# A change to a kernel

A Trainium2 kernel in raw Bass. Each change is traced through the code before it is run; then its result is given, and at the end why.

## The inputs

From the reference program:

~~~python
kernel_name = 'mk_conv_seq_d4_conv_nhwc256_r4_2fbc25'
~~~

The reference program's inputs, by name, type and shape:

~~~text
x: float32 [8, 16, 16, 64]
L0_conv_wq: float32 [64, 8]
L0_conv_bq: float32 [8]
L0_conv_wk: float32 [64, 8]
L0_conv_bk: float32 [8]
L0_conv_wv: float32 [64, 64]
L0_conv_bv: float32 [64]
L1_conv_gn_scale: float32 [64]
L1_conv_gn_bias: float32 [64]
L1_conv_Wq: float32 [64, 64]
L1_conv_bq: float32 [64]
L1_conv_Wk: float32 [64, 64]
L1_conv_bk: float32 [64]
L1_conv_Wv: float32 [64, 64]
L1_conv_bv: float32 [64]
L1_conv_Wo: float32 [64, 64]
L1_conv_bo: float32 [64]
L2_conv_in_proj_w: float32 [192, 64]
L2_conv_in_proj_b: float32 [192]
L2_conv_out_w: float32 [64, 64]
L2_conv_out_b: float32 [64]
L2_conv_w1: float32 [256, 64]
L2_conv_b1: float32 [256]
L2_conv_w2: float32 [64, 256]
L2_conv_b2: float32 [64]
L2_conv_g1: float32 [64]
L2_conv_beta1: float32 [64]
L2_conv_g2: float32 [64]
L2_conv_beta2: float32 [64]
L3_conv_w1: float32 [1, 1, 64, 128]
L3_conv_b1: float32 [128]
L3_conv_g1: float32 [128]
L3_conv_be1: float32 [128]
L3_conv_m1: float32 [128]
L3_conv_v1: float32 [128]
L3_conv_w2: float32 [3, 3, 4, 128]
L3_conv_b2: float32 [128]
L3_conv_g2: float32 [128]
L3_conv_be2: float32 [128]
L3_conv_m2: float32 [128]
L3_conv_v2: float32 [128]
L3_conv_w3: float32 [1, 1, 128, 64]
L3_conv_b3: float32 [64]
~~~

## The kernel

This version passes the check below. Parts that the changes do not touch are left out, as marked.

~~~python
from contextlib import ExitStack
import concourse.bass as bass
from concourse import mybir
F32 = mybir.dt.float32
F32R = mybir.dt.float32r
ALU = mybir.AluOpType
ACT = mybir.ActivationFunctionType
AX = mybir.AxisListType
IMAGES, SIDE, CH = 8, 16, 64
TOK = SIDE * SIDE
PAIRS = IMAGES // 2
GROUPS = PAIRS // 2
BLK = TOK // 128
RC = CH // 8
HEADS, HD = 8, 8
# ... lines 16 to 18 left out
PAD = SIDE + 2
HEX_RUNS = [[(-1, 0), (0, 0), (1, 0)], [(0, -1), (0, 1)], [(1, -1), (-1, 1)]]
NB = sum(len(run) for run in HEX_RUNS)
EPS_GN, EPS_LN, EPS_BN = 1e-6, 1e-5, 1e-3
# ... lines 23 to 30 left out
COL["in_proj_b"] = len(COL)
COL["L2_conv_b1"] = len(COL) + 2
COLS = COL["L2_conv_b1"] + FH
STRIPS, CONV_BLOCKS = 4, CM // 32
# ... lines 35 to 41 stand in the diff
def pack_width(pack):
    return sum(n for _, n in PACKS[pack])
def build(nc, t, out):
    ctx = ExitStack()
    with ctx:
        def sb(name, *shape):
            return ctx.enter_context(nc.sbuf_tensor(name, list(shape), F32))
        def sem(name):
            return ctx.enter_context(nc.semaphore(name))
        low = [ctx.enter_context(nc.psum_tensor(f"bank{i}", [128, 512], F32)) for i in range(6)]
        duo = ctx.enter_context(nc.psum_tensor("duo", [128, 1024], F32))
        bank = [b[:, :] for b in low] + [duo[:, 0:512], duo[:, 512:1024]]
        S_BANK = bank[0:3]
        T_BANK = bank[3:5]
        O_BANK = bank[5]
        W_BANK = bank[6:8]
        CAST_BANKS = [(bank[0], bank[1]), (bank[2], bank[3])]
        D_BANK = bank[4:6]
        head_cast = sb("head_cast", 128, 2 * PAIRS, 128)
# ... lines 61 to 66 stand in the diff
        for p, parts in PACKS.items():
            at = 0
            for name, n in parts:
                table[name] = packed[p][:, at:at + n]
                at += n
        vcol, ident, centre = table["vcol"], table["ident"], table["centre"]
        inT = table["inT_bd"].rearrange("p (k m) -> p k m", k=3)
# ... lines 74 to 77 left out
        wvo1 = sb("wvo1", 128, 128)
# ... lines 79 to 81 left out
        qb8 = sb("qb8", 128, 1)
# ... lines 83 to 92 left out
        probT = sb("probT", 128, 4, BLK, TOK)
        nmax = sb("nmax", 128, 2 * IMAGES, BLK)
        rsum = sb("rsum", 128, 2 * IMAGES, BLK)
        rrec = sb("rrec", 128, 2 * IMAGES, BLK)
# ... lines 97 to 109 stand in the diff
        v1 = sb("v1", 128, PAIRS * BLK, 128)
        zT = sb("zT", 128, PAIRS, TOK)
        q2 = sb("q2", 128, PAIRS, TOK)
# ... lines 113 to 123 stand in the diff
        lnv = sb("lnv", 128, 2, 512)
        rstd = sb("rstd", 128, 2, 512)
        xhat = sb("xhat", 128, 2, 512)
        x1 = sb("x1", 128, GROUPS, 512)
# ... lines 128 to 131 left out
        x3 = sq
        fin = sb("fin", 128, GROUPS, 512)
        x_in = [sem(f"x_in{j}") for j in range(PAIRS)]
        tables_in = {p: sem(f"{p}_in") for p in PACKS}
# ... lines 136 to 141 stand in the diff
        prep_ps = sem("prep_ps")
        prep_sb = sem("prep_sb")
        qk0_ps, q0_sb = sem("qk0_ps"), sem("q0_sb")
        kz0_act, kz0_dve = sem("kz0_act"), sem("kz0_dve")
        v0_ps, v0_sb = sem("v0_ps"), sem("v0_sb")
        scores_ps = sem("scores_ps")
        max_ready = sem("max_ready")
        exp_done = sem("exp_done")
        norm_done = sem("norm_done")
        probT_ps, probT_sb = sem("probT_ps"), sem("probT_sb")
        pv_ps = sem("pv_ps")
        attn_out = sem("attn_out")
        stats_sb, gstats_ps, gstats_sb = sem("stats_sb"), sem("gstats_ps"), sem("gstats_sb")
        gvar_ready, grs_ready = sem("gvar_ready"), sem("grs_ready")
        h_ready = sem("h_ready")
        qkv1_ps, q1_sb, k1_sb, v1_sb = sem("qkv1_ps"), sem("q1_sb"), sem("k1_sb"), sem("v1_sb")
        kv2_border = sem("kv2_border")
# ... lines 159 to 165 stand in the diff
        lnv_sb, rstd_sb = sem("lnv_sb"), sem("rstd_sb")
        xhat_sb, ln_out = sem("xhat_sb"), sem("ln_out")
        ff_ps, ff_act, ff_dve = sem("ff_ps"), sem("ff_act"), sem("ff_dve")
        c1_ps, c1_sb, c2_ps, c2_sb = sem("c1_ps"), sem("c1_sb"), sem("c2_ps"), sem("c2_sb")
        shift_dve, shift_pool = sem("shift_dve"), sem("shift_pool")
        bn_ready = sem("bn_ready")
        c3_ps, fin_sb = sem("c3_ps"), sem("fin_sb")
        def col(name, k=0):
            r = COL[name] + k
            return vcol[:, r:r + 1]
        def hexview(buf, j, run, rows=SIDE, row0=0):
            (q0, r0), (q1_, r1_) = run[0], run[1]
            step = (r1_ - r0) * PAD + (q1_ - q0)
            base = buf[:, j, 1 + r0 + row0:1 + r0 + row0 + rows, 1 + q0:1 + q0 + SIDE]
            a = [list(x) for x in base.ap]
            return bass.AP(tensor=base.tensor, offset=base.offset,
                           ap=[a[0], [step, len(run)]] + a[1:])
        def rep(ap, n):
            a = [list(x) for x in ap.ap]
# ... lines 185 to 192 stand in the diff
            d, f = (slice(1, SIDE), slice(0, SIDE - 1)) if s == 0 else (slice(0, SIDE - 1), slice(1, SIDE))
            return engine.tensor_copy(strips[32 * s:32 * s + 32, c % 2, r, :, 1:1 + SIDE, d],
                                      strips[32:64, c % 2, r, :, 1:1 + SIDE, f])
        @block.sync
        def _(sp):
# ... lines 198 to 206 left out
            sp.wait_ge(stored, 16 * GROUPS)
        @block.gpsimd
        def _(pool):
            g = nc.gpsimd
            g.memset(flat(kz0[:, :, :]), 0.0).then_inc(zeroed, 1)
            g.memset(flat(kz1[:, :, :]), 0.0).then_inc(zeroed, 1)
            g.memset(strips[:, :, :, :, :, :].rearrange("p a b c d e -> p (a b c d e)"), 0.0)\
                .then_inc(zeroed, 1)
            g.memset(flat(head_cast[:, :, :]), 0.0).then_inc(pool_step, 1)
# ... lines 216 to 222 stand in the diff
                .then_inc(consts, 1)
            pool.wait_ge(tables_in["p0"], 16)
            for buf, k in ((k2, 1), (v2, 2)):
                for h in range(GROUPS):
                    g.tensor_scalar(buf[:, 2 * h:2 * h + 2, :, :].rearrange("p a b c -> p (a b c)"),
# ... lines 228 to 247 stand in the diff
                                avprod[:, j % 2, 1:NB - 1:2, :], ALU.add).then_inc(avsum_sb, 1)
            for c in range(4):
                pool.wait_ge(c1_sb, CONV_BLOCKS * (c + 1))
                shift(g, c, 3, 0)
                shift(g, c, 3, 2).then_inc(shift_pool, 1)
        @block.scalar
        def _(act):
# ... lines 255 to 258 left out
            s.activation(qb8[:, :], col("L1_conv_bq"), ACT.Copy, scale=CH ** -0.5).then_inc(qb8_ready, 1)
            act.wait_ge(zeroed, 1)
            for gr in range(GROUPS):
                act.wait_ge(qk0_ps, gr + 1)
                qb, kb, _ = L0_BANKS[gr]
                s.activation(q0[:, gr, :], qb[:, 0:TOK], ACT.Relu, bias=col("L0_conv_bq")).then_inc(q0_sb, 1)
                for n in range(2):
                    h = slice(32 * n, 32 * n + 32)
                    s.activation(kz0[h, 4 * gr + n, :], kb[h, 0:TOK], ACT.Relu,
                                 bias=col("L0_conv_bk")[h]).then_inc(kz0_act, 1)
            def exps(n):
                act.wait_ge(max_ready, n + 1)
                if n >= 3:
                    act.wait_ge(norm_done, BLK * (n - 2))
                for b in range(BLK):
                    s.activation(prob[:, n % 3, b, :], S_BANK[n % 3][:, b * TOK:(b + 1) * TOK], ACT.Exp,
                                 bias=nmax[:, n, b:b + 1], accum_out=rsum[:, n, b:b + 1]).then_inc(exp_done, 1)
            def copy_probT(n):
                act.wait_ge(probT_ps, n + 1)
# ... lines 278 to 318 stand in the diff
                else:
                    act.wait_ge(d_ps, n - 1)
                    act.wait_ge(var_ps, n - 1)
                s.activation(sq[:, n % 2, :], D_BANK[n % 2], ACT.Square, bias=cb[:, n // 2:n // 2 + 1])\
                    .then_inc(sq_sb, 1)
            def inverse_std(n):
                act.wait_ge(var_ps, n + 1)
                s.activation(lnv[:, n % 2, :], bank[6], ACT.Ln, bias=epsln[:, :]).then_inc(lnv_sb, 1)
# ... lines 327 to 329 left out
                s.activation(rstd[:, n % 2, :], lnv[:, n % 2, :], ACT.Exp, scale=-0.5).then_inc(rstd_sb, 1)
            def relu_ff(gr):
                for h in range(FH):
                    m = 4 * gr + 2 * h
                    act.wait_ge(ff_ps, m + 1)
                    s.activation(ffh[:, gr, h, 0, :], bank[m % 4], ACT.Relu,
                                 bias=col("L2_conv_b1", h)).then_inc(ff_act, 1)
            def conv1_out(c):
# ... lines 338 to 343 left out
                for r in range(CONV_BLOCKS):
                    h = slice(32 * r, 32 * r + 32)
                    s.activation(strips[32:64, c % 2, r, :, 1:1 + SIDE, :],
                                 bank[c][h, :].rearrange("p (j a b) -> p j a b", j=2, b=SIDE),
                                 ACT.Relu, bias=bnsh[h, 0:1], scale=bninv[h, 0:1]).then_inc(c1_sb, 1)
# ... lines 349 to 371 left out
        def _(dve):
            v = nc.vector
            step = [0]
            def done(ins):
                step[0] += 1
                ins.then_inc(dve_step, 1)
                dve.wait_ge(dve_step, step[0])
            dve.wait_ge(tables_in["p0"], 16)
            dve.wait_ge(zeroed, 1)
            for gr in range(GROUPS):
                dve.wait_ge(qk0_ps, gr + 1)
                for n in range(2, 4):
                    h = slice(32 * n, 32 * n + 32)
                    v.tensor_scalar(kz0[h, 4 * gr + n, :], L0_BANKS[gr][1][h, 0:TOK],
                                    col("L0_conv_bk")[h], 0.0, ALU.add, ALU.max).then_inc(kz0_dve, 1)
                dve.wait_ge(v0_ps, gr + 1)
                v.tensor_copy(flat(v0[:, 4 * gr:4 * gr + 4, :]), L0_BANKS[gr][2]).then_inc(v0_sb, 1)
            def maxes(n):
                dve.wait_ge(scores_ps, n + 1)
                v.tensor_reduce(nmax[:, n, :], S_BANK[n % 3].rearrange("p (b m) -> p b m", b=BLK),
                                AX.X, ALU.max, negate=True).then_inc(max_ready, 1)
            def normalise(n):
                dve.wait_ge(exp_done, BLK * (n + 1))
# ... lines 395 to 397 left out
                for b in range(BLK):
                    v.tensor_scalar(probn[:, n % 2, b, :], prob[:, n % 3, b, :], rrec[:, n, b:b + 1], None,
                                    ALU.mult).then_inc(norm_done, 1)
            def residual(p):
                j = p % PAIRS
                dve.wait_ge(pv_ps, p + 1)
# ... lines 404 to 445 stand in the diff
                v.tensor_copy(wvo1[:, :], W_BANK[0][:, 0:128])
                v.tensor_copy(outc[:, :], W_BANK[0][:, 128:256])
                v.tensor_copy(flat(w2c[:, :, :]), W_BANK[0][:, 256:384])
                v.tensor_copy(cb[:, 0:2], W_BANK[0][:, 384:386])
                v.tensor_tensor(cb[:, 2:3], W_BANK[0][:, 386:387], col("L1_conv_bo"), ALU.add)\
                    .then_inc(prep_sb, 1)
            def batch_norm_variances():
                for k, nm in enumerate(("L3_conv_v1", "L3_conv_v2")):
                    ins = v.tensor_scalar(bnv[:, k:k + 1], col(nm), EPS_BN, None, ALU.add)
                ins.then_inc(bn_ready, 1)
            def batch_norm():
                dve.wait_ge(bn_ready, 2)
                for k, (gm, b, mn, be) in enumerate((("L3_conv_g1", "L3_conv_b1", "L3_conv_m1", "L3_conv_be1"),
                                                     ("L3_conv_g2", "L3_conv_b2", "L3_conv_m2", "L3_conv_be2"))):
                    v.tensor_tensor(bnv[:, k:k + 1], col(b), col(mn), ALU.subtract)
                    done(v.tensor_tensor(bninv[:, k:k + 1], bnr[:, k:k + 1], col(gm), ALU.mult))
                    ins = v.scalar_tensor_tensor(out=bnsh[:, k:k + 1], in0=bnv[:, k:k + 1],
# ... lines 463 to 538 stand in the diff
                dst, gain, shift = ((x1, "L2_conv_g1", "L2_conv_beta1") if n < 2
                                    else (x2, "L2_conv_g2", "L2_conv_beta2"))
                dve.wait_ge(rstd_sb, n + 1)
                v.scalar_tensor_tensor(out=xhat[:, gr, :], in0=D_BANK[gr], scalar=cb[:, n // 2:n // 2 + 1],
                                       in1=rstd[:, gr, :], op0=ALU.add, op1=ALU.mult).then_inc(xhat_sb, 1)
# ... lines 544 to 546 left out
            def relu_ff(gr):
                for h in range(FH):
                    m = 4 * gr + 2 * h + 1
                    dve.wait_ge(ff_ps, m + 1)
                    v.tensor_scalar(ffh[:, gr, h, 1, :], bank[m % 4], col("L2_conv_b1", h), 0.0,
                                    ALU.add, ALU.max).then_inc(ff_dve, 1)
# ... lines 553 to 577 left out
        def _(pe):
            mm = nc.tensor.matmul
            pe.wait_ge(tables_in["p0"], 16)
            for gr in range(GROUPS):
                v_bank = L0_BANKS[gr][2]
                for j in range(2):
                    pe.wait_ge(x_in[2 * gr + j], 16)
                    for n in range(2):
                        ins = mm(L0_BANKS[gr][n][64 * j:64 * j + 64, 0:TOK],
                                 table["wqk0"][:, 64 * n:64 * n + 64], xT[:, 2 * gr + j, :],
                                 start=True, stop=True)
                ins.then_inc(qk0_ps, 1)
                for j in range(2):
                    for b in range(BLK):
                        ins = mm(v_bank[:, (2 * j + b) * 128:(2 * j + b + 1) * 128],
                                 xT[:, 2 * gr + j, b * 128:b * 128 + 128], table["wv0_bd"],
                                 start=True, stop=True)
                ins.then_inc(v0_ps, 1)
            def scores(n):
                if n >= 3:
                    pe.wait_ge(exp_done, BLK * (n - 2))
                if n < IMAGES:
                    pe.wait_ge(q0_sb, n // 4 + 1)
                    pe.wait_ge(kz0_act, 2 * (n // 4 + 1))
                    pe.wait_ge(kz0_dve, 2 * (n // 4 + 1))
                    if n == 2:
                        pe.wait_ge(v0_sb, 2)
# ... lines 605 to 612 stand in the diff
                             start=True, stop=True)
                ins.then_inc(scores_ps, 1)
            def transposes(n):
                pe.wait_ge(norm_done, BLK * (n + 1))
# ... lines 617 to 622 left out
                for mb in range(BLK):
                    for b in range(BLK):
                        ins = nc.tensor.transpose(T_BANK[n % 2][:, mb * TOK + b * 128:mb * TOK + b * 128 + 128],
                                                  probn[:, n % 2, b, mb * 128:mb * 128 + 128], ident)
                ins.then_inc(probT_ps, 1)
            def attend(p):
                j = p % PAIRS
                pe.wait_ge(probT_sb, 2 * p + 2)
                if p:
                    pe.wait_ge(attn_out, p)
# ... lines 633 to 639 stand in the diff
                        ins = mm(O_BANK[64 * i:64 * i + 64, 0:TOK], val[:, 2 * j + mb, 64 * i:64 * i + 64],
                                 probT[:, (2 * p + i) % 4, mb, :], start=mb == 0, stop=mb == BLK - 1)
                ins.then_inc(pv_ps, 1)
            def prepare():
# ... lines 644 to 649 left out
                for h in range(FH):
                    mm(b[:, 256 + h * CH:256 + h * CH + CH], table["w2"][:, h * 128:h * 128 + 128],
                       centre[:, 0:CH], start=True, stop=True)
# ... lines 653 to 686 stand in the diff
                    for h in range(2):
                        for jp in range(2):
                            row = 64 * h + 32 * jp
                            ins = mm(duo[row:row + 32, k0 * 128:k1 * 128], head_sum[:, 16 - 16 * gr:48 - 16 * gr],
                                     qkprod[:, jp, k0:k1, 128 * h:128 * h + 128],
# ... lines 692 to 750 stand in the diff
                    ins = mm(o, outc[:, :], avsum[:, j % 2, k, :], start=False, stop=k == NB // 2 - 1)
                ins.then_inc(av_used, 1)
            def variance(n):
                pe.wait_ge(sq_sb, n + 1)
                if n:
                    pe.wait_ge(lnv_sb, n)
                mm(bank[6], table["mean64"], sq[:, n % 2, :], start=True, stop=True).then_inc(var_ps, 1)
            def feed_forward1(gr):
                pe.wait_ge(ln_out, gr + 1)
                for h in range(FH):
                    for i in range(2):
# ... lines 762 to 764 left out
                        mm(bank[m % 4], w1T[:, i, h, :], x1[:, gr, :], start=True, stop=True).then_inc(ff_ps, 1)
            def feed_forward2(gr):
                mm(D_BANK[gr], centre, x1[:, gr, :], start=True, stop=False)
                for h in range(FH):
                    pe.wait_ge(ff_act, 2 * gr + h + 1)
                    pe.wait_ge(ff_dve, 2 * gr + h + 1)
                    for i in range(2):
                        ins = mm(D_BANK[gr][64 * i:64 * i + 64, :], w2c[:, h, :], ffh[:, gr, h, i, :],
                                 start=False, stop=h == FH - 1)
                ins.then_inc(d_ps, 1)
            def conv1(c):
# ... lines 776 to 780 left out
                mm(bank[c], c1[:, i, :], x2[:, gr, :], start=True, stop=True).then_inc(c1_ps, 1)
            def conv2(c):
# ... lines 783 to 788 left out
                for ty in range(3):
                    for r in range(CONV_BLOCKS):
                        ins = mm(bank[7 - c % 2][32 * r:32 * r + 32, :], ctap[:, r, ty, :],
                                 strips[:, c % 2, r, :, ty:ty + SIDE, :], start=ty == 0, stop=ty == 2)
                ins.then_inc(c2_ps, 1)
            def conv3(gr):
                for i in range(2):
                    pe.wait_ge(c2_sb, 2 * gr + i + 1)
# ... lines 797 to 811 stand in the diff
            feed_forward1(1)
            variance(2)
            feed_forward2(1)
# ... lines 815 to 826 left out
def packed_inputs(inputs):
    import numpy as np
    f = {k: np.asarray(v) for k, v in inputs.items()}
    part = {name: np.zeros((128, n), np.float32) for p in PACKS.values() for name, n in p}
# ... lines 831 to 863 left out
    for r in range(CONV_BLOCKS):
        for ty in range(3):
            for tx in range(3):
                for g in range(8):
                    at = 32 * (3 * r + ty) + 4 * g
                    m = 32 * r + 4 * g
                    part["ctap"][32 * tx + 4 * g:32 * tx + 4 * g + 4, at:at + 4] = \
                        f["L3_conv_w2"][ty, tx, :, m:m + 4]
# ... lines 872 to 877 stand in the diff
    arrays = {p: np.concatenate([part[name] for name, _ in parts], axis=1) for p, parts in PACKS.items()}
    x = f["x"].reshape(PAIRS, 2, TOK, CH)
    arrays["xT"] = np.ascontiguousarray(x.transpose(1, 3, 0, 2).reshape(128, PAIRS * TOK))
# ... lines 881 to 894 left out
~~~

## The check

Each version is built for the chip and then run in the instruction-level simulator with its race detector on. The run must end, and the outputs must be finite and agree with the reference within bounds. A version can fail by a data race, a semaphore race, a deadlock, NaN or inf, wrong values, a read of memory that it has not written, or a refusal by the build. The simulator fills memory that was never written with NaN and refuses most reads of bytes that still belong to an earlier tile.

## Change 1, to the kernel above

~~~diff
--- before.py
+++ after.py
@@ -35,7 +35,7 @@
 PACKS = {
     "p0": [("wqk0", 128), ("wv0_bd", 128), ("vcol", COLS), ("ident", 128)],
     "p1": [("wq1_bd", 128), ("wk1_bd", 128), ("wv1T_bd", 128), ("wo1_bd", 128), ("pairavg", 128),
-           ("centre", 128)],
+           ("centre", 128), ("pairdiff", 128)],
     "p2": [("inT_bd", 3 * 128), ("outw_bd", 128), ("w1T", 2 * FH * 128), ("w2", DFF),
            ("mean64", 128), ("head_sum", 48), ("c1", 2 * CM), ("ctap", CONV_BLOCKS * 3 * 32), ("c3", CH)],
 }
@@ -61,6 +61,7 @@
         head_cast_r = ctx.enter_context(nc.sbuf_tensor("head_cast_r", [128, 2 * PAIRS, 128], F32R))
         epsln = sb("epsln", 128, 1)
         minus_half = sb("minus_half", 128, 4)
+        epsgn = sb("epsgn", 128, 3)
         zeros = sb("zeros", 128, 2 * PAD * PAD)
         packed = {p: sb(p, 128, pack_width(p)) for p in PACKS}
         table = {}
@@ -97,13 +98,11 @@
         yT = sb("yT", 128, PAIRS, TOK)
         bnst = sb("bnst", 128, PAIRS, 6)
         mv = sb("mv", 128, PAIRS, 2)
-        sq4 = sb("sq4", 128, PAIRS)
-        gmv = sb("gmv", 128, PAIRS, 2)
+        gmv = sb("gmv", 128, PAIRS, 3)
         gvar = sb("gvar", 128, PAIRS)
         grs = sb("grs", 128, PAIRS)
         gsc = sb("gsc", 128, PAIRS)
         gbi = sb("gbi", 128, PAIRS)
-        gtmp = sb("gtmp", 128, PAIRS)
         hT = sb("hT", 128, PAIRS, TOK)
         q1 = sb("q1", 128, PAIRS, TOK)
         kz1 = sb("kz1", 128, IMAGES, TOK)
@@ -113,11 +112,11 @@
         k2 = sb("k2", 128, PAIRS, PAD, PAD)
         v2 = sb("v2", 128, PAIRS, PAD, PAD)
         qkprod = sb("qkprod", 128, 2, NB, TOK)
-        smax = sb("smax", 128, 128)
-        sexp = sb("sexp", 128, NB, 128)
-        att = sb("att", 128, NB, 128)
-        att_hi = ctx.enter_context(nc.sbuf_tensor("att_hi", [128, NB, 128], F32R))
-        att_lo = ctx.enter_context(nc.sbuf_tensor("att_lo", [128, NB, 128], F32R))
+        smax = sb("smax", 128, 2, 64)
+        sexp = sb("sexp", 128, 2, NB, 64)
+        att = sb("att", 128, 2, NB, 64)
+        att_hi = ctx.enter_context(nc.sbuf_tensor("att_hi", [128, 2, NB, 64], F32R))
+        att_lo = ctx.enter_context(nc.sbuf_tensor("att_lo", [128, 2, NB, 64], F32R))
         avsum = sb("avsum", 128, 2, NB // 2, TOK)
         avprod = qkprod
         sq = sb("sq", 128, 2, 512)
@@ -136,6 +135,7 @@
         stored = sem("stored")
         zeroed = sem("zeroed")
         consts = sem("consts")
+        eps_ready = sem("eps_ready")
         pool_step = sem("pool_step")
         dve_step = sem("dve_step")
         qb8_ready = sem("qb8_ready")
@@ -159,7 +159,8 @@
         qkv2_ps, q2_sb, k2_sb, v2_sb = sem("qkv2_ps"), sem("q2_sb"), sem("k2_sb"), sem("v2_sb")
         prod_dve, prod_pool = sem("prod_dve"), sem("prod_pool")
         hexs_ps, cast_r = sem("hexs_ps"), sem("cast_r")
-        hex_shift, hex_exp, att_ready = sem("hex_shift"), sem("hex_exp"), sem("att_ready")
+        hex_shift, hex_exp = sem("hex_shift"), sem("hex_exp")
+        att_f32, att_upper, att_lower = sem("att_f32"), sem("att_upper"), sem("att_lower")
         cast_ps, avprod_sb, avsum_sb = sem("cast_ps"), sem("avprod_sb"), sem("avsum_sb")
         av_used = sem("av_used")
         d_ps, sq_sb, var_ps = sem("d_ps"), sem("sq_sb"), sem("var_ps")
@@ -185,8 +186,11 @@
             return bass.AP(tensor=ap.tensor, offset=ap.offset, ap=[a[0], [0, n]] + a[1:])
         block = ctx.enter_context(nc.Block())
         NATT = 2 * IMAGES
-        SLOTS = NATT + 4
+        SLOTS = NATT + 7
         L0_BANKS = [(bank[6], bank[7], bank[5]), (bank[3], bank[4], bank[2])]
+        PROJ2 = [(bank[6], bank[7], bank[6])] * 2 + [(bank[1], bank[2], bank[0])] * 2
+        UNITS = [(0, 0), (1, 0), (0, 1), (1, 1), (2, 0), (3, 0), (2, 1), (3, 1)]
+        LAST_UNIT = [3, 4, 7, 8]
         def flat(ap):
             return ap.rearrange("p a b -> p (a b)")
         def shift(engine, c, r, s):
@@ -216,7 +220,9 @@
             g.memset(minus_half[:, :], -0.5).then_inc(pool_step, 1)
             g.memset(epsln[:, :], EPS_LN).then_inc(pool_step, 1)
             g.memset(zeros[:, :], 0.0).then_inc(pool_step, 1)
-            pool.wait_ge(pool_step, 4)
+            g.memset(epsgn[:, :], 0.0).then_inc(pool_step, 1)
+            pool.wait_ge(pool_step, 5)
+            g.memset(epsgn[:, 1:2], EPS_GN).then_inc(eps_ready, 1)
             v = head_cast[:, :, :].rearrange("p u (a b) -> p u a b", b=HD)
             g.affine_select(out=v, in_=v, compare_op=ALU.not_equal, fill=1.0, base=0,
                             pattern=[[-16, 2 * PAIRS], [-1, 16], [0, HD]], channel_multiplier=1)\
@@ -228,20 +234,20 @@
                                     zeros[:, :], col("in_proj_b", k), None, ALU.add).then_inc(kv2_border, 1)
             pool.wait_ge(bn_ready, 1)
             g.tensor_tensor(bnr[:, :], bnv[:, :], minus_half[:, 0:2], ALU.pow).then_inc(bn_ready, 1)
-            for gr in range(GROUPS):
-                pool.wait_ge(gvar_ready, gr + 1)
-                g.tensor_tensor(grs[:, 2 * gr:2 * gr + 2], gvar[:, 2 * gr:2 * gr + 2],
-                                minus_half[:, 0:2], ALU.pow).then_inc(grs_ready, 1)
             for j in range(PAIRS):
-                pool.wait_ge(q2_sb, j // 2 + 1)
-                pool.wait_ge(k2_sb, j // 2 + 1)
+                pool.wait_ge(gvar_ready, j + 1)
+                g.tensor_tensor(grs[:, j:j + 1], gvar[:, j:j + 1], minus_half[:, 0:1], ALU.pow)\
+                    .then_inc(grs_ready, 1)
+            for j in range(PAIRS):
+                pool.wait_ge(q2_sb, j + 1)
+                pool.wait_ge(k2_sb, j + 1)
                 if j == 2:
                     pool.wait_ge(hexs_ps, 1)
                 q = rep(q2[:, j, :].rearrange("p (a b) -> p a b", b=SIDE), 2)
                 g.tensor_tensor(qkprod[:, j % 2, 5:7, :].rearrange("p k (a b) -> p k a b", b=SIDE),
                                 q, hexview(k2, j, HEX_RUNS[2]), ALU.mult).then_inc(prod_pool, 1)
             for j in range(PAIRS):
-                pool.wait_ge(avprod_sb, 2 * j + 2)
+                pool.wait_ge(avprod_sb, LAST_UNIT[j])
                 if j >= 2:
                     pool.wait_ge(av_used, j - 1)
                 g.tensor_tensor(avsum[:, j % 2, :, :], avprod[:, j % 2, 0:NB - 1:2, :],
@@ -278,41 +284,45 @@
                 if n >= 4:
                     act.wait_ge(pv_ps, n // 2 - 1)
                 s.activation(flat(probT[:, n % 4, :, :]), T_BANK[n % 2], ACT.Copy).then_inc(probT_sb, 1)
-            def keys_queries1(gr):
-                if gr == 0:
+            def keys_queries1(j):
+                if j == 0:
                     act.wait_ge(qb8_ready, 1)
                     act.wait_ge(zeroed, 2)
-                act.wait_ge(qkv1_ps, 3 * gr + 1)
-                s.activation(flat(q1[:, 2 * gr:2 * gr + 2, :]), W_BANK[0],
-                             ACT.Identity, bias=qb8[:, :], scale=CH ** -0.5).then_inc(q1_sb, 1)
-                act.wait_ge(qkv1_ps, 3 * gr + 2)
+                act.wait_ge(qkv1_ps, 3 * j + 1)
+                s.activation(q1[:, j, :], W_BANK[0][:, 0:TOK], ACT.Identity, bias=qb8[:, :],
+                             scale=CH ** -0.5).then_inc(q1_sb, 1)
+                act.wait_ge(qkv1_ps, 3 * j + 2)
                 for i in range(2):
                     h = slice(64 * i, 64 * i + 64)
-                    s.activation(kz1[h, 4 * gr + i:4 * gr + i + 3:2, :],
-                                 W_BANK[1][h, :].rearrange("p (a b) -> p a b", a=2), ACT.Identity,
+                    s.activation(kz1[h, 2 * j + i, :], W_BANK[1][h, 0:TOK], ACT.Identity,
                                  bias=col("L1_conv_bk")[h]).then_inc(k1_sb, 1)
-            def keys_queries2(gr, banks):
+            def keys_queries2(j):
                 act.wait_ge(kv2_border, 4)
-                act.wait_ge(qkv2_ps, 3 * gr + 1)
-                s.activation(flat(q2[:, 2 * gr:2 * gr + 2, :]), banks[0],
-                             ACT.Identity, bias=col("in_proj_b", 0)).then_inc(q2_sb, 1)
-                act.wait_ge(qkv2_ps, 3 * gr + 2)
-                s.activation(k2[:, 2 * gr:2 * gr + 2, 1:1 + SIDE, 1:1 + SIDE],
-                             banks[1].rearrange("p (j a b) -> p j a b", j=2, b=SIDE),
+                act.wait_ge(qkv2_ps, 3 * j + 1)
+                s.activation(q2[:, j, :], PROJ2[j][0][:, 0:TOK], ACT.Identity, bias=col("in_proj_b", 0))\
+                    .then_inc(q2_sb, 1)
+                act.wait_ge(qkv2_ps, 3 * j + 2)
+                s.activation(k2[:, j, 1:1 + SIDE, 1:1 + SIDE],
+                             PROJ2[j][1][:, 0:TOK].rearrange("p (a b) -> p a b", b=SIDE),
                              ACT.Identity, bias=col("in_proj_b", 1)).then_inc(k2_sb, 1)
             for n in range(SLOTS):
                 if n < NATT:
                     exps(n)
                 if 2 <= n < NATT + 2:
                     copy_probT(n - 2)
-                if n in (7, 11):
-                    keys_queries1(n // 4 - 1)
-                if n == 15:
-                    keys_queries2(0, W_BANK)
-            keys_queries2(1, S_BANK)
-            act.wait_ge(hex_shift, 1)
-            s.activation(flat(sexp[:, :, :]), flat(sexp[:, :, :]), ACT.Exp, scale=float(HD) ** -0.5)\
-                .then_inc(hex_exp, 1)
+                if n in (6, 8, 10, 12):
+                    keys_queries1(n // 2 - 3)
+                if n in (13, 15, 17, 19):
+                    if n == 13:
+                        s.preload_act_table_set("natural_log_exp_and_others")
+                    keys_queries2((n - 13) // 2)
+            for c in range(2):
+                act.wait_ge(hex_shift, c + 1)
+                s.activation(flat(sexp[:, c, :, :]), flat(sexp[:, c, :, :]), ACT.Exp,
+                             scale=float(HD) ** -0.5).then_inc(hex_exp, 1)
+            for c in range(2):
+                act.wait_ge(att_f32, c + 1)
+                s.activation(flat(att_hi[:, c, :, :]), flat(att[:, c, :, :]), ACT.Copy).then_inc(att_upper, 1)
             def squares(n):
                 if n < 2:
                     act.wait_ge(av_used, 2 * n + 2)
@@ -404,42 +414,32 @@
                 bias, src, dst = (col("L0_conv_bv"), xT, yT) if p < PAIRS else (cb[:, 2:3], yT, zT)
                 v.scalar_tensor_tensor(out=dst[:, j, :], in0=O_BANK[:, 0:TOK], scalar=bias, in1=src[:, j, :],
                                        op0=ALU.add, op1=ALU.add).then_inc(attn_out, 1)
-            def stats(gr):
-                dve.wait_ge(attn_out, 2 * gr + 2)
-                pr = slice(2 * gr, 2 * gr + 2)
-                for f, o, i in ((v.bn_stats, bnst, yT), (v.bn_aggr, mv, bnst)):
-                    for j in (2 * gr, 2 * gr + 1):
-                        f(o[:, j, :], i[:, j, :]).then_inc(dve_step, 1)
-                    step[0] += 2
-                    dve.wait_ge(dve_step, step[0])
-                done(v.tensor_tensor(sq4[:, pr], mv[:, pr, 0], mv[:, pr, 0], ALU.mult))
-                v.tensor_tensor(mv[:, pr, 1], mv[:, pr, 1], sq4[:, pr], ALU.add).then_inc(stats_sb, 1)
-            def group_variance(gr):
-                pr = slice(2 * gr, 2 * gr + 2)
-                dve.wait_ge(gstats_ps, gr + 1)
-                v.tensor_copy(flat(gmv[:, pr, :]), W_BANK[0][:, 0:4]).then_inc(gstats_sb, 1)
-                dve.wait_ge(gstats_sb, gr + 1)
-                done(v.tensor_tensor(gtmp[:, pr], gmv[:, pr, 0], gmv[:, pr, 0], ALU.mult))
-                v.scalar_tensor_tensor(out=gvar[:, pr], in0=gmv[:, pr, 1], scalar=EPS_GN, in1=gtmp[:, pr],
-                                       op0=ALU.add, op1=ALU.subtract).then_inc(gvar_ready, 1)
-            def group_norm(gr):
-                pr = slice(2 * gr, 2 * gr + 2)
-                dve.wait_ge(grs_ready, gr + 1)
-                done(v.tensor_scalar(gsc[:, pr], grs[:, pr], col("L1_conv_gn_scale"), None, ALU.mult))
-                done(v.tensor_tensor(gtmp[:, pr], gmv[:, pr, 0], gsc[:, pr], ALU.mult))
-                done(v.tensor_scalar(gbi[:, pr], gtmp[:, pr], -1.0, col("L1_conv_gn_bias"),
-                                     ALU.mult, ALU.add))
-                for j in (2 * gr, 2 * gr + 1):
-                    v.tensor_scalar(hT[:, j, :], yT[:, j, :], gsc[:, j:j + 1], gbi[:, j:j + 1],
-                                    ALU.mult, ALU.add).then_inc(h_ready, 1)
-            def values1(gr):
-                dve.wait_ge(qkv1_ps, 3 * gr + 3)
-                v.tensor_copy(flat(v1[:, 4 * gr:4 * gr + 4, :]), W_BANK[0]).then_inc(v1_sb, 1)
-            def values2(gr, b):
+            def stats(j):
+                dve.wait_ge(attn_out, j + 1)
+                done(v.bn_stats(bnst[:, j, :], yT[:, j, :]))
+                v.bn_aggr(mv[:, j, :], bnst[:, j, :]).then_inc(stats_sb, 1)
+            def group_variance(j):
+                dve.wait_ge(gstats_ps, j + 1)
+                dve.wait_ge(eps_ready, 1)
+                v.tensor_tensor(gmv[:, j, :], W_BANK[0][:, 0:3], epsgn[:, :], ALU.add).then_inc(gstats_sb, 1)
+                dve.wait_ge(gstats_sb, j + 1)
+                v.scalar_tensor_tensor(out=gvar[:, j:j + 1], in0=gmv[:, j, 2:3], scalar=gmv[:, j, 2:3],
+                                       in1=gmv[:, j, 1:2], op0=ALU.mult, op1=ALU.add).then_inc(gvar_ready, 1)
+            def group_norm(j):
+                dve.wait_ge(grs_ready, j + 1)
+                done(v.tensor_scalar(gsc[:, j:j + 1], grs[:, j:j + 1], col("L1_conv_gn_scale"), None, ALU.mult))
+                done(v.scalar_tensor_tensor(out=gbi[:, j:j + 1], in0=gmv[:, j, 0:1], scalar=gsc[:, j:j + 1],
+                                            in1=col("L1_conv_gn_bias"), op0=ALU.mult, op1=ALU.subtract))
+                v.tensor_scalar(hT[:, j, :], yT[:, j, :], gsc[:, j:j + 1], gbi[:, j:j + 1],
+                                ALU.mult, ALU.subtract).then_inc(h_ready, 1)
+            def values1(j):
+                dve.wait_ge(qkv1_ps, 3 * j + 3)
+                v.tensor_copy(flat(v1[:, 2 * j:2 * j + 2, :]), W_BANK[0][:, 0:TOK]).then_inc(v1_sb, 1)
+            def values2(j):
                 dve.wait_ge(kv2_border, 4)
-                dve.wait_ge(qkv2_ps, 3 * gr + 3)
-                v.tensor_scalar(v2[:, 2 * gr:2 * gr + 2, 1:1 + SIDE, 1:1 + SIDE],
-                                b.rearrange("p (j a b) -> p j a b", j=2, b=SIDE),
+                dve.wait_ge(qkv2_ps, 3 * j + 3)
+                v.tensor_scalar(v2[:, j, 1:1 + SIDE, 1:1 + SIDE],
+                                PROJ2[j][2][:, 0:TOK].rearrange("p (a b) -> p a b", b=SIDE),
                                 col("in_proj_b", 2), None, ALU.add).then_inc(v2_sb, 1)
             def prepared():
                 dve.wait_ge(prep_ps, 1)
@@ -463,76 +463,78 @@
                                                  scalar=bninv[:, k:k + 1], in1=col(be),
                                                  op0=ALU.mult, op1=ALU.add)
                 ins.then_inc(bn_ready, 1)
-            def key_products(gr):
-                for j in (2 * gr, 2 * gr + 1):
-                    dve.wait_ge(q2_sb, gr + 1)
-                    dve.wait_ge(k2_sb, gr + 1)
-                    if gr:
-                        dve.wait_ge(hexs_ps, gr)
-                    k0 = 0
-                    for run in HEX_RUNS[:2]:
-                        q = rep(q2[:, j, :].rearrange("p (a b) -> p a b", b=SIDE), len(run))
-                        ins = v.tensor_tensor(qkprod[:, j % 2, k0:k0 + len(run), :]
-                                              .rearrange("p k (a b) -> p k a b", b=SIDE),
-                                              q, hexview(k2, j, run), ALU.mult)
-                        k0 += len(run)
-                    ins.then_inc(prod_dve, 1)
+            def key_products(j):
+                dve.wait_ge(q2_sb, j + 1)
+                dve.wait_ge(k2_sb, j + 1)
+                if j == 2:
+                    dve.wait_ge(hexs_ps, 1)
+                k0 = 0
+                for run in HEX_RUNS[:2]:
+                    q = rep(q2[:, j, :].rearrange("p (a b) -> p a b", b=SIDE), len(run))
+                    ins = v.tensor_tensor(qkprod[:, j % 2, k0:k0 + len(run), :]
+                                          .rearrange("p k (a b) -> p k a b", b=SIDE),
+                                          q, hexview(k2, j, run), ALU.mult)
+                    k0 += len(run)
+                ins.then_inc(prod_dve, 1)
             for n in range(SLOTS):
                 if n < NATT:
                     maxes(n)
-                if n in (7, 11):
-                    group_variance(n // 4 - 1)
-                if n in (8, 12):
-                    values1(n // 4 - 2)
-                if n >= 4 and n % 2 == 0:
+                if n in (7, 9, 11, 13):
+                    values1((n - 7) // 2)
+                if n in (5, 7, 9, 11):
+                    group_variance((n - 5) // 2)
+                if n in (14, 16, 18, 20):
+                    values2((n - 14) // 2)
+                if 4 <= n < NATT + 4 and n % 2 == 0:
                     residual((n - 4) // 2)
-                if n in (6, 10):
-                    stats((n - 6) // 4)
+                if n in (4, 6, 8, 10):
+                    stats((n - 4) // 2)
                 if 1 <= n <= NATT:
                     normalise(n - 1)
-                if n in (7, 11):
-                    group_norm(n // 4 - 1)
+                if n in (5, 7, 9, 11):
+                    group_norm((n - 5) // 2)
+                if n in (14, 16, 18, 20):
+                    key_products((n - 14) // 2)
+                if n == 2:
+                    batch_norm_variances()
                 if n == 3:
-                    batch_norm_variances()
-                if n == 4:
                     prepared()
-                if n == 9:
-                    v.tensor_copy(flat(head_cast_r[:, :, :]), flat(head_cast[:, :, :])).then_inc(cast_r, 1)
                 if n == 13:
                     batch_norm()
-                if n == 16:
-                    values2(0, W_BANK[0])
-                    key_products(0)
-            values2(1, S_BANK[2])
-            key_products(1)
+                if n == 15:
+                    v.tensor_copy(flat(head_cast_r[:, :, :]), flat(head_cast[:, :, :])).then_inc(cast_r, 1)
             dve.wait_ge(hexs_ps, GROUPS)
-            sc = duo[:, 0:NB * 128]
-            done(v.tensor_reduce(smax[:, :], sc.rearrange("p (k n) -> p n k", k=NB), AX.X, ALU.max))
-            v.tensor_tensor(sexp[:, :, :], sc.rearrange("p (k n) -> p k n", k=NB), rep(smax[:, :], NB),
-                            ALU.subtract).then_inc(hex_shift, 1)
-            dve.wait_ge(hex_exp, 1)
-            done(v.tensor_reduce(smax[:, :], sexp[:, :, :].rearrange("p k n -> p n k"), AX.X, ALU.add))
-            done(v.reciprocal(smax[:, :], smax[:, :]))
-            for k0, k1 in ((0, 3), (3, NB)):
-                done(v.tensor_tensor(att[:, k0:k1, :], sexp[:, k0:k1, :], rep(smax[:, :], k1 - k0), ALU.mult))
-                done(v.tensor_copy(att_hi[:, k0:k1, :], att[:, k0:k1, :]))
-                v.tensor_tensor(att_lo[:, k0:k1, :], att[:, k0:k1, :], att_hi[:, k0:k1, :].bitcast(F32),
-                                ALU.subtract).then_inc(att_ready, 1)
+            sc = duo[:, 0:NB * 128].rearrange("p (k c n) -> p c k n", k=NB, c=2)
+            for c in range(2):
+                done(v.tensor_reduce(smax[:, c, :], sc[:, c, :, :].rearrange("p k n -> p n k"), AX.X, ALU.max))
+                v.tensor_tensor(sexp[:, c, :, :], sc[:, c, :, :], rep(smax[:, c, :], NB),
+                                ALU.subtract).then_inc(hex_shift, 1)
+            for c in range(2):
+                dve.wait_ge(hex_exp, c + 1)
+                done(v.tensor_reduce(smax[:, c, :], sexp[:, c, :, :].rearrange("p k n -> p n k"), AX.X, ALU.add))
+                done(v.reciprocal(smax[:, c, :], smax[:, c, :]))
+                v.tensor_tensor(att[:, c, :, :], sexp[:, c, :, :], rep(smax[:, c, :], NB), ALU.mult)\
+                    .then_inc(att_f32, 1)
+                dve.wait_ge(att_upper, c + 1)
+                v.tensor_tensor(att_lo[:, c, :, :], att[:, c, :, :], att_hi[:, c, :, :].bitcast(F32),
+                                ALU.subtract).then_inc(att_lower, 1)
             for m in range(2 * PAIRS):
-                j, h = m // 2, m % 2
-                if j >= 2 and h == 0:
+                j, c = UNITS[m]
+                if m >= 4 and c == 0:
                     dve.wait_ge(av_used, j - 1)
                     dve.wait_ge(avsum_sb, j - 1)
                 dve.wait_ge(cast_ps, m + 1)
-                k0 = 0
-                for n, run in enumerate(HEX_RUNS):
-                    src, off = (CAST_BANKS[m % 2][0], 0) if n == 0 else (CAST_BANKS[m % 2][1], (k0 - 3) * 128)
-                    ins = v.tensor_tensor(
-                        avprod[:, j % 2, k0:k0 + len(run), 128 * h:128 * h + 128]
-                        .rearrange("p k (a b) -> p k a b", b=SIDE),
-                        src[:, off:off + 128 * len(run)].rearrange("p (k a b) -> p k a b", k=len(run), b=SIDE),
-                        hexview(v2, j, run, SIDE // 2, SIDE // 2 * h), ALU.mult)
-                    k0 += len(run)
+                for h in range(2):
+                    k0 = 0
+                    src = CAST_BANKS[m % 2][h][:, 0:NB * 64].rearrange("p (k a b) -> p k a b", k=NB, b=SIDE)
+                    for run in HEX_RUNS:
+                        k1 = k0 + len(run)
+                        ins = v.tensor_tensor(
+                            avprod[:, j % 2, k0:k1, 128 * h + 64 * c:128 * h + 64 * c + 64]
+                            .rearrange("p k (a b) -> p k a b", b=SIDE),
+                            src[:, k0:k1, :, :], hexview(v2, j, run, SIDE // 4, SIDE // 2 * h + SIDE // 4 * c),
+                            ALU.mult)
+                        k0 = k1
                 ins.then_inc(avprod_sb, 1)
             def layer_norm(n):
                 gr = n % 2
@@ -605,8 +607,8 @@
                     q, k = q0[:, n // 4, :], kz0[:, n, :]
                 else:
                     m = n - IMAGES
-                    pe.wait_ge(q1_sb, m // 4 + 1)
-                    pe.wait_ge(k1_sb, 2 * (m // 4 + 1))
+                    pe.wait_ge(q1_sb, m // 2 + 1)
+                    pe.wait_ge(k1_sb, 2 * (m // 2 + 1))
                     q, k = q1[:, m // 2, :], kz1[:, m, :]
                 for b in range(BLK):
                     ins = mm(S_BANK[n % 3][:, b * TOK:(b + 1) * TOK], q[:, b * 128:b * 128 + 128], k,
@@ -633,7 +635,7 @@
                 if p < PAIRS:
                     val = v0
                 else:
-                    pe.wait_ge(v1_sb, j // 2 + 1)
+                    pe.wait_ge(v1_sb, j + 1)
                     val = v1
                 for mb in range(BLK):
                     for i in range(2):
@@ -653,34 +655,48 @@
                 for k, name in enumerate(("L2_conv_out_b", "L2_conv_b2")):
                     mm(b[:, 384 + k:385 + k], centre, col(name), start=True, stop=True)
                 mm(b[:, 386:387], table["wo1_bd"], col("L1_conv_bv"), start=True, stop=True).then_inc(prep_ps, 1)
-            def group_stats(gr):
-                pe.wait_ge(stats_sb, gr + 1)
-                if gr == 0:
+            def group_stats(j):
+                pe.wait_ge(stats_sb, j + 1)
+                if j == 0:
                     pe.wait_ge(prep_sb, 1)
                     pe.wait_ge(kz0_act, 2)
                     pe.wait_ge(kz0_dve, 2)
                 else:
-                    pe.wait_ge(v1_sb, gr)
-                mm(W_BANK[0][:, 0:4], table["pairavg"], flat(mv[:, 2 * gr:2 * gr + 2, :]),
-                   start=True, stop=True).then_inc(gstats_ps, 1)
-            def project1(gr):
-                pe.wait_ge(h_ready, 2 * gr + 2)
-                h2 = flat(hT[:, 2 * gr:2 * gr + 2, :])
-                mm(W_BANK[0], table["wq1_bd"], h2, start=True, stop=True).then_inc(qkv1_ps, 1)
-                if gr:
-                    pe.wait_ge(k1_sb, 2 * gr)
-                mm(W_BANK[1], table["wk1_bd"], h2, start=True, stop=True).then_inc(qkv1_ps, 1)
-            def project1_values(gr):
-                pe.wait_ge(q1_sb, gr + 1)
-                for j in range(2):
-                    for b in range(BLK):
-                        ins = mm(W_BANK[0][:, (2 * j + b) * 128:(2 * j + b + 1) * 128],
-                                 hT[:, 2 * gr + j, b * 128:b * 128 + 128], wvo1[:, :], start=True, stop=True)
+                    pe.wait_ge(v1_sb, j)
+                mm(W_BANK[0][:, 0:2], table["pairavg"], mv[:, j, :], start=True, stop=True)
+                mm(W_BANK[0][:, 2:3], table["pairdiff"], mv[:, j, 0:1], start=True, stop=True)\
+                    .then_inc(gstats_ps, 1)
+            def project1(j):
+                pe.wait_ge(h_ready, j + 1)
+                mm(W_BANK[0][:, 0:TOK], table["wq1_bd"], hT[:, j, :], start=True, stop=True).then_inc(qkv1_ps, 1)
+                if j:
+                    pe.wait_ge(k1_sb, 2 * j)
+                mm(W_BANK[1][:, 0:TOK], table["wk1_bd"], hT[:, j, :], start=True, stop=True).then_inc(qkv1_ps, 1)
+            def project1_values(j):
+                pe.wait_ge(q1_sb, j + 1)
+                for b in range(BLK):
+                    ins = mm(W_BANK[0][:, b * 128:b * 128 + 128],
+                             hT[:, j, b * 128:b * 128 + 128], wvo1[:, :], start=True, stop=True)
                 ins.then_inc(qkv1_ps, 1)
-            def project2(gr, k, b):
-                mm(b, inT[:, k, :], flat(zT[:, 2 * gr:2 * gr + 2, :]), start=True, stop=True)\
-                    .then_inc(qkv2_ps, 1)
+            def project2(j, k):
+                if k == 0:
+                    pe.wait_ge(attn_out, PAIRS + j + 1)
+                    if j == 0:
+                        pe.wait_ge(v1_sb, PAIRS)
+                        pe.wait_ge(k1_sb, 2 * PAIRS)
+                    if j == 2:
+                        pe.wait_ge(exp_done, BLK * NATT)
+                    if j % 2:
+                        pe.wait_ge(v2_sb, j)
+                if k == 1 and j % 2:
+                    pe.wait_ge(k2_sb, j)
+                if k == 2:
+                    pe.wait_ge(q2_sb, j + 1)
+                mm(PROJ2[j][k][:, 0:TOK], inT[:, k, :], zT[:, j, :], start=True, stop=True).then_inc(qkv2_ps, 1)
             def head_sums(gr):
+                if gr == 0:
+                    pe.wait_ge(v2_sb, 2)
+                    pe.wait_ge(k2_sb, 2)
                 pe.wait_ge(prod_dve, 2 * gr + 2)
                 pe.wait_ge(prod_pool, 2 * gr + 2)
                 for k0, k1 in ((0, 4), (4, NB)):
@@ -692,59 +708,49 @@
                                      start=gr == 0, stop=gr == GROUPS - 1)
                 ins.then_inc(hexs_ps, 1)
             for n in range(SLOTS):
-                if n in (7, 11):
-                    group_stats(n // 4 - 1)
+                if n in (7, 9, 11, 13):
+                    project1_values((n - 7) // 2)
+                if n in (5, 7, 9, 11):
+                    group_stats((n - 5) // 2)
                 if n < NATT:
                     scores(n)
-                if n in (8, 12):
-                    project1_values(n // 4 - 2)
-                if n >= 4 and n % 2 == 0:
+                if 4 <= n < NATT + 4 and n % 2 == 0:
                     attend((n - 4) // 2)
+                if n in (6, 8, 10, 12):
+                    project1((n - 6) // 2)
+                if n in (13, 15, 17, 19):
+                    project2((n - 13) // 2, 0)
+                    project2((n - 13) // 2, 1)
                 if 2 <= n < NATT + 2:
                     transposes(n - 2)
-                if n == 3:
+                if n == 2:
                     prepare()
-                if n in (7, 11):
-                    project1(n // 4 - 1)
-                if n == 15:
-                    pe.wait_ge(attn_out, PAIRS + 2)
-                    pe.wait_ge(v1_sb, 2)
-                    project2(0, 0, W_BANK[0])
-                    pe.wait_ge(k1_sb, 4)
-                    project2(0, 1, W_BANK[1])
-                if n == 16:
-                    pe.wait_ge(q2_sb, 1)
-                    project2(0, 2, W_BANK[0])
-            pe.wait_ge(attn_out, PAIRS + 4)
-            pe.wait_ge(exp_done, BLK * NATT)
-            for k in range(3):
-                project2(1, k, S_BANK[k])
-            pe.wait_ge(v2_sb, 1)
-            pe.wait_ge(k2_sb, 1)
-            head_sums(0)
+                if n in (14, 16, 18, 20):
+                    project2((n - 14) // 2, 2)
+                if n == 17:
+                    head_sums(0)
             head_sums(1)
             def cast(m):
-                j, h = m // 2, m % 2
+                j, c = UNITS[m]
                 if m == 0:
                     pe.wait_ge(cast_r, 1)
-                    pe.wait_ge(k2_sb, 2)
-                    pe.wait_ge(q2_sb, 2)
-                    pe.wait_ge(v2_sb, 2)
+                    pe.wait_ge(k2_sb, PAIRS)
+                    pe.wait_ge(v2_sb, PAIRS)
                     pe.wait_ge(probT_sb, NATT)
                 if m >= 2:
                     pe.wait_ge(avprod_sb, m - 1)
-                w = head_cast_r[:, 4 * h + 2 * (j % 2) + j // 2, :]
-                for n, (k0, k1) in enumerate(((0, 3), (3, NB))):
-                    if m == 0:
-                        pe.wait_ge(att_ready, n + 1)
+                if m in (0, 2):
+                    pe.wait_ge(att_lower, c + 1)
+                for h in range(2):
+                    w = head_cast_r[:, 4 * h + 2 * (j % 2) + j // 2, :]
                     for a in (att_hi, att_lo):
-                        ins = mm(CAST_BANKS[m % 2][n][:, 0:(k1 - k0) * 128], w, a[:, k0:k1, :],
+                        ins = mm(CAST_BANKS[m % 2][h][:, 0:NB * 64], w, flat(a[:, c, :, :]),
                                  start=a is att_hi, stop=a is att_lo)
                 ins.then_inc(cast_ps, 1)
             def out_proj(j):
                 o = D_BANK[j // 2][:, TOK * (j % 2):TOK * (j % 2) + TOK]
                 mm(o, centre, zT[:, j, :], start=True, stop=False)
-                pe.wait_ge(avprod_sb, 2 * j + 2)
+                pe.wait_ge(avprod_sb, LAST_UNIT[j])
                 mm(o, outc[:, :], avprod[:, j % 2, NB - 1, :], start=False, stop=False)
                 pe.wait_ge(avsum_sb, j + 1)
                 for k in range(NB // 2):
@@ -797,15 +803,17 @@
                     ins = mm(D_BANK[gr][64 * i:64 * i + 64, :], table["c3"], c2out[:, gr, i, :],
                              start=True, stop=True)
                 ins.then_inc(c3_ps, 1)
-            cast(0)
-            cast(1)
-            for j in range(PAIRS):
-                if j + 1 < PAIRS:
-                    cast(2 * j + 2)
-                    cast(2 * j + 3)
-                if j == 2:
-                    variance(0)
-                out_proj(j)
+            for m in range(4):
+                cast(m)
+            cast(4)
+            out_proj(0)
+            cast(5)
+            out_proj(1)
+            cast(6)
+            cast(7)
+            variance(0)
+            out_proj(2)
+            out_proj(3)
             feed_forward1(0)
             variance(1)
             feed_forward2(0)
@@ -872,6 +880,7 @@
     eye = np.eye(128, dtype=np.float32)
     part["ident"][:, :] = eye
     part["pairavg"][:, :] = np.kron(np.eye(64), np.full((2, 2), 0.5))
+    part["pairdiff"][:, :] = np.kron(np.eye(64), np.array([[0.5, -0.5], [-0.5, 0.5]]))
     part["mean64"][:, :] = np.kron(np.eye(2), np.full((64, 64), 1.0 / CH))
     part["centre"][:, :] = np.eye(128) - np.kron(np.eye(2), np.full((64, 64), 1.0 / CH))
     part["head_sum"][:, 16:32] = np.kron(np.eye(16), np.ones((HD, 1)))
~~~

### Trace

1. The diff, in order.
- `PACKS` p1 gains `pairdiff` (128 columns). `epsgn` [128,3] is added, `sq4` and `gtmp` go, and `gmv` becomes 3 wide.
- `smax`, `sexp`, `att`, `att_hi` and `att_lo` are split into two 64-column halves.
- Semaphores `eps_ready`, `att_f32`, `att_upper` and `att_lower` replace `att_ready`.
- `SLOTS` is NATT + 7 = 23. `PROJ2`, `UNITS` and `LAST_UNIT` are new.
- Pool: the `epsgn` memsets, a per-pair `pow`, and new counts on `q2_sb`, `k2_sb` and `avprod_sb`.
- ACT: `keys_queries1` and `keys_queries2` run per pair, the Exp runs in halves, and ACT makes `att_hi`.
- DVE: `stats`, `group_variance`, `group_norm`, `values1`, `values2` and `key_products` run per pair with a new slot order. The softmax and `avprod` loops are re-tiled.
- PE: `group_stats`, `project1`, `project1_values` and `project2` run per pair with a new slot order. `head_sums(0)` moves to slot 17, and the casts and output projections are reordered.
- Host: `pairdiff` is filled.

2. Pool constants. Five memsets raise `pool_step` ahead of `pool.wait_ge(pool_step, 5)`: `head_cast`, `minus_half`, `epsln`, `zeros` and `epsgn`. Only then does `g.memset(epsgn[:, 1:2], EPS_GN).then_inc(eps_ready, 1)` run, and DVE waits on `eps_ready` before reading `epsgn`. Both the overlapping rewrite and the cross-engine read are ordered.

3. Group-norm arithmetic. `pairavg` gives the mean m and the average variance v, while `pairdiff` on the means gives d = (a-b)/2. Then `gvar` = d·d + (v + eps), which is the variance of two equal halves plus eps. The bias is gbi = m·gsc - bias, and hT = y·gsc - gbi = (y-m)·gsc + bias. The signs agree. `epsgn` columns 0 and 2 are zero, so the mean and d pass unchanged. `gmv` takes one PSUM input and one SBUF input, which is legal.

4. W_BANK[0] (bank 6) has one tenant at a time for pair j: `group_stats(j)`, then the q projection, then the values, then `group_stats(j+1)`. The q projection waits on `h_ready`, which comes after `gmv` was read. The values wait on `q1_sb`. The next `group_stats` waits with `pe.wait_ge(v1_sb, j)`. The bank reuse is therefore guarded. Whether those guards can all be met depends on the slot order of each queue.

5. First trip, pair 0. PE slot 4 runs `scores(4)`, `attend(0)` and `transposes(2)`. DVE slot 4 runs `maxes(4)`, `residual(0)`, `stats(0)` and `normalise(3)`, so `stats_sb` = 1. PE slot 5 then runs `group_stats(0)`, needing `stats_sb` >= 1, `prep_sb` >= 1 and the two kz0 counts of 2. `prepared()` runs in DVE slot 3 and `prepare()` in PE slot 2. Some waits inside `prepare` are left out. `scores(5)` follows, so DVE slot 5 passes `maxes(5)`, then `group_variance(0)`, `normalise(4)` and `group_norm(0)`, with Pool's `pow` between. `h_ready` becomes 1. No cycle arises here.

6. Slot 6. PE runs `scores(6)` (`scores_ps` = 7), `attend(1)`, `project1(0)` (`h_ready` >= 1, met) and `transposes(4)`. ACT runs `exps(6)`, `copy_probT(4)` and `keys_queries1(0)`, giving `q1_sb` = 1. DVE runs `maxes(6)`, which needs `scores_ps` >= 7 and is met, then `residual(1)`, `stats(1)` (`stats_sb` = 2) and `normalise(5)`. `values1` is not in DVE slot 6, so `v1_sb` is still 0.

7. Slot 7 on PE. The loop's order is
`if n in (7, 9, 11, 13): project1_values((n - 7) // 2)`
`if n in (5, 7, 9, 11): group_stats((n - 5) // 2)`
`if n < NATT: scores(n)`.
So `project1_values(0)` issues (`q1_sb` >= 1) and raises `qkv1_ps` to 3. Next is `group_stats(1)`: `stats_sb` >= 2 holds, and the else branch requires `v1_sb` >= 1. `scores(7)`, which would raise `scores_ps` from 7 to 8, stands behind this wait.

8. Slot 7 on DVE. The order is `if n < NATT: maxes(n)`, then `if n in (7, 9, 11, 13): values1((n - 7) // 2)`. `maxes(7)` begins with `dve.wait_ge(scores_ps, n + 1)`, which is `scores_ps` >= 8. Only after it comes `values1(0)`, the sole place that does `.then_inc(v1_sb, 1)`. Could an earlier slot or another engine supply either count? `scores_ps` is raised only at the end of `scores(n)`, once per call. Slots 0 to 6 give 7. `v1_sb` is raised only in `values1`, first called with j = 0 at n = 7. Neither count has another source.

9. The cycle is PE waiting for `v1_sb` 1, held behind DVE's wait for `scores_ps` 8, held behind PE's wait. The waits sit in each engine's own instruction stream, which the Trainium skill's architecture overview describes as having its own sequencer and program counter. A later instruction of that stream cannot pass them. The old order had `values1(0)` at slot 8 and `group_stats(1)` at slot 11, so three slots separated the pair. The new placement puts both in slot 7, on the wrong sides of `scores` and `maxes`.

10. Remaining places, briefly. The attention halves form a chain: `att_f32` (DVE), `att_upper` (ACT), `att_lower` (DVE), then the cast on PE. `hex_shift` and `hex_exp` count to 2 consistently. `LAST_UNIT` = [3, 4, 7, 8] matches the positions of (0,1), (1,1), (2,1) and (3,1) in `UNITS`. `cast` writes 7·64 = 448 columns, within one 512-column bank. None of these is reached.

11. Forecast. The slot 7 cycle depends on no timing: every schedule has PE at `group_stats(1)` and DVE at `maxes(7)`. The earlier slots printed show no ordering fault that would come first; the left-out lines of `prepare` are not judged. The kernel is expected to stop with PE and DVE waiting on each other, with ACT and Pool starved behind them.

Verdict before the run: it deadlocks (chance of passing: 3 in 100).

### Result

The version deadlocked.

~~~text
DeadlockException: Deadlock detected!
simulate(): machine quiescent with 18 timeline(s) still parked — deadlock:
  Core 0: DVE waits for PE, PE waits for DVE.
  Core 0: DVE is stuck at I-460 (TensorReduce, kernel.py:401): scores_ps (Sem122) is 7 and must be >= 8. PE I-926 (Matmult, kernel.py:614) would add 1, but comes 5 instructions after I-919, where PE is stuck; 8 more instructions would add to it.
  Core 0: PE is stuck at I-919 (Matmult, kernel.py:666): v1_sb (Sem139) is 0 and must be >= 1. DVE I-462 (TensorCopy, kernel.py:437) would add 1, but comes 1 instruction after I-460, where DVE is stuck; 3 more instructions would add to it.
  Core 0: SP is stuck at I-58 (DMACopy, kernel.py:210): fin_sb (Sem176) is 0 and must be >= 1. DVE I-775 (TensorScal
~~~

## Trying a fix

Steps 7 to 9 found it: PE stands in `group_stats(1)` with `v1_sb` 0 of 1, DVE in `maxes(7)` with `scores_ps` 7 of 8. With DVE's order kept, `scores(7)` must precede that wait; moving `group_stats` behind `scores` supplies this and keeps the bank guard. The message is cut at SP.

~~~diff
--- before.py
+++ after.py
@@ -711,8 +711,8 @@
                 if n in (7, 9, 11, 13):
                     project1_values((n - 7) // 2)
+                if n < NATT:
+                    scores(n)
                 if n in (5, 7, 9, 11):
                     group_stats((n - 5) // 2)
-                if n < NATT:
-                    scores(n)
                 if 4 <= n < NATT + 4 and n % 2 == 0:
                     attend((n - 4) // 2)
~~~

After `scores(7)`, DVE passes `maxes(7)` and runs `values1(0)`, whose inputs `project1_values(0)` already issued; `v1_sb` then frees `group_stats(1)` ahead of `group_variance(1)`. Slots 9 and 11 repeat this. In slot 13 `project2(0, 0)` already waits for `v1_sb` 4 behind `scores(13)`. No count or bank guard changes. The remaining risk is a fault that the deadlock hid, in the re-tiled softmax and casts or in left-out lines. Chance of passing: 85 in 100.

The patched version passed the check.

The pass confirms that `scores(n)` ahead of `group_stats` frees all three later pairs; the patched version was not run on a chip. It cures the fault: the `v1_sb` wait stays and can be met. Given up is the early place of `group_stats`, also in slot 5, where no cycle stood. By the printed order, `values1` ahead of `maxes` on DVE would also do, but no run tested that.

## Why change 1 failed

The rule that decides the case, from the code and the message, is that a wait holds everything behind it in its own stream, including an increment that the partner needs. Before the change, `values1(0)` stood in slot 8 and `group_stats(1)` in slot 11, so the wait on `v1_sb` never had to be met within the slot that raised it. The hang guide in the Trainium skill lists unsatisfiable semaphore waits as a usual cause of kernel hangs, so a chip would be expected to stop too (not run).

The trace in hindsight. The forecast was right, and steps 7 to 9 decided it. Steps 5 and 11 leave open the omitted waits inside `prepare`; the result settles that doubt, since PE got past `prepare()` and `group_stats(0)` to reach I-919. Step 10's places were not reached in the failing run. They stand unchanged in the patched version, which passed.

To carry over. When per-pair work is moved into new slots of unrolled engine loops, write out both engines' order, inside each shared slot and across slots, and check that no wait stands ahead of the instruction its partner needs in order to reach the matching increment.
